# Graph layer: edge attention, random-feature linear attention and routed experts

A Trainium2 kernel in raw Bass, and a series of changes to it. Each change is traced through the code, then its result is given.

The kernel handles 6250 nodes as 50 tiles of 125 rows, taken in 25 groups of two tiles. In the first phase the sync queue loads x, the vector queue normalises it with square roots taken by the scalar queue, and the tensor queue transposes it and forms per-head logits in PSUM bank 4. The call add_bias moves those logits into elr_sb and store_logits writes them to two DRAM tables. Later phases run random-feature attention, edge softmax and aggregation, gate balancing, and eight experts over routed rows. Each queue is hand-written with explicit semaphores; most loops run trip 0 as straight code and the other trips under Fori, and Steps counts a queue's waits on its own results.

## The inputs

The reference program's inputs, by name, type and shape:

~~~text
x: float32 [6250, 512]
src: int32 [100000]
dst: int32 [100000]
L0_gnn_W_src: float32 [512, 512]
L0_gnn_b_src: float32 [512]
L0_gnn_W_dst: float32 [512, 512]
L0_gnn_b_dst: float32 [512]
L0_gnn_W_val: float32 [512, 512]
L0_gnn_b_val: float32 [512]
L0_gnn_attn_l: float32 [8, 64]
L0_gnn_attn_r: float32 [8, 64]
L0_mix_Wq: float32 [512, 512]
L0_mix_Wk: float32 [512, 512]
L0_mix_Wv: float32 [512, 512]
L0_mix_Wo: float32 [512, 512]
L0_mix_omega_q: float32 [64, 64]
L0_mix_omega_k: float32 [64, 64]
L0_ffn_gate_w: float32 [1, 512, 8]
L0_ffn_experts: float32 [8, 512, 512]
~~~

## The kernel

This version passes the check below. Parts that the changes do not touch are left out, as marked.

~~~python
import concourse.bass as bass
from concourse import mybir
from contextlib import ExitStack
FP32 = mybir.dt.float32
INT32 = mybir.dt.int32
BF16 = mybir.dt.bfloat16
ALU = mybir.AluOpType
ACT = mybir.ActivationFunctionType
AX = mybir.AxisListType
N, D = 6250, 512
E = 100000
H, F = 8, 64
P = 125
T = N // P
ET = E // P
KC = D // 128
GT = 2 * P
G = N // GT
C = H // 2
NCH = 16
CL = E // NCH
CT = CL // P
X = 8
CAP = N // X
SLOT = 112
XT = 7
XR = SLOT * XT
ROWS = X * XR
RING = 16
NF = 5
HR = 10
TOPS = 25
MIDS = ET // TOPS
TB = 4
NB = -(-CT // TB)
EPS_LN = 1e-5
EPS_PHI = 1e-8
FCLAMP = 50.0
FAR = -1.0e30
BITS = 30
SINK = 8
SCALE = F ** -0.5
class Steps:
    def __init__(self, eng, sem, passed=None):
        self.passed = passed
        self.eng, self.sem, self.base, self.n, self.i, self.per = eng, sem, 0, 0, 0, 0
    def loop(self, i, per):
        if self.per == 0:
            self.base += self.n
        self.n, self.i, self.per = 0, i, per
    def end(self, trips):
        assert self.n == self.per, (self.n, self.per)
        self.base, self.n, self.i, self.per = self.base + trips * self.per, 0, 0, 0
    def done(self, ins, apart=False):
        self.n += 1
        ins.then_inc(self.sem, 1)
        self.eng.wait_ge(self.sem, self.i * self.per + self.base + self.n)
        if apart:
            self.eng.sem_inc(self.passed, 1)
def trips(eng, n, trip):
    trip(0)
    with eng.Fori(1, n) as i:
        trip(i)
# ... lines 64 to 74 left out
def rev(a):
    return a[:, ::-1]
def gps_layer(nc, x, srcT, dstT, dst, W_src, b_src, W_dst, b_dst, W_val, b_val, attn_l, attn_r,
              Wq, Wk, Wv, Wo, omega_q, omega_k, gate_w, experts, out):
    ctx = ExitStack()
    with ctx:
        def sb(name, shape, dt=FP32):
            return ctx.enter_context(nc.sbuf_tensor(name, shape, dt))
        def sem(name):
            return ctx.enter_context(nc.semaphore(name))
        def dram(name, shape):
            return nc.dram_tensor(name, shape, FP32, kind="Internal").ap()
# ... lines 87 to 105 left out
        EW = R2[0:P, 0:ET * H].rearrange("p (t h) -> p t h", h=H)
        WS = [R2[:, 6400 + 2048 * i:8448 + 2048 * i].rearrange("p (k n) -> p k n", k=KC) for i in range(4)]
# ... lines 108 to 110 left out
        ELP = R2[0:P, 0:ET * H].rearrange("p (g c h) -> p g c h", c=NCH, h=H)
# ... lines 112 to 139 left out
        gw = sb("gw", [128, KC, X])
        eps = sb("eps", [128, 1])
        kvb = R1[:, 25000:25512].rearrange("p (c n) -> p c n", c=C)
        kob = R1[:, 25512:26024].rearrange("p (c n) -> p c n", c=C)
        kvacc = sb("kvacc", [128, 2, 258])
        hi_tab = sb("hi_tab", [1, T + 1], INT32)
        work = sb("work", [128, 6400])
        pring = work[0:P, 6072:6072 + 2 * HR * H].rearrange("p (a n) -> p a n", a=2)
        def wk(a, n):
            return work[:, a:a + n]
        x_in = [wk(1024 * b, 1024).rearrange("p (j n) -> p j n", j=2) for b in range(2)]
        xn = [wk(2048 + 1024 * b, 1024).rearrange("p (j n) -> p j n", j=2) for b in range(2)]
        elr_sb = wk(4096, 32).rearrange("p (j n) -> p j n", j=2)
        st6 = wk(4128, 12).rearrange("p (j n) -> p j n", j=2)
        mv = wk(4140, 4).rearrange("p (j n) -> p j n", j=2)
        std = wk(4144, 2)
        rstd = wk(4146, 2)
        xT1 = [wk(4200 + 1000 * b, 1000) for b in range(2)]
        xT13 = [a_.rearrange("p (k n) -> p k n", k=KC) for a_ in xT1]
        xT = [wk(1000 * b, 1000).rearrange("p (k n) -> p k n", k=KC) for b in range(2)]
        ts = wk(2000, 1000)
        ts3 = ts.rearrange("p (k n) -> p k n", k=KC)
        ts2 = wk(3000, 1000)
        ts23 = ts2.rearrange("p (k n) -> p k n", k=KC)
        phi = wk(4000, 1024).rearrange("p (j n) -> p j n", j=2)
# ... lines 165 to 195 left out
        sm = sb("sm", [P, 8, X])
        smi = sb("smi", [P, 4, X], INT32)
        xs = [R1[0:SLOT, D * s:D * (s + 1)] for s in range(2)]
        xsT = [R1[:, 1024 + 448 * s:1472 + 448 * s] for s in range(2)]
        ys = [R1[0:SLOT, 2048 + D * s:2560 + D * s] for s in range(2)]
        yg = [R1[0:P, 3072 + D * s:3584 + D * s] for s in range(NF)]
        xf = [R1[0:P, 3072 + D * (NF + s):3584 + D * (NF + s)] for s in range(NF)]
        ps = ctx.enter_context(nc.psum_tensor("ps", [128, 8, 512], FP32))
        def two(b, rows=128):
            return ps[0:rows, b:b + 2, 0:500]
        def chunk(b, k, lo, n, rows=128):
            return ps[0:rows, b + k // 2, (k % 2) * GT + lo:(k % 2) * GT + lo + n]
        names = """elr_params omega_params xn_ready xnT_ready elr_ready elr_written idx_loaded val_params proj_params
            consts_ready row_ready er_back elr_psum v_psum vg_read lq_psum wo_loaded er_started ert_loaded
            xm_ready wo_psum attn_ready dst_loaded ends_ready ends_written segmax_ready sp_passed xm_back
            x1_ready x1_kept xn2_ready block_summed experts_loaded scattered xs_transposed y_ready out_ready
            pool_step pool_passed tops_loaded node_ready looked_up starts_moved chunk_er logits_kept iota_ready
            zero_written weights_kept tile_free vals_ready slots_ready xn2_kept onehot_free acc_free welr_ready
            xn_transposed v_ones fq_read kt_psum lq_read vg_psum v_copied fk_read fk_psum kt_copied qt_psum
            phi_ready kv_added kv_psum qt_copied fq_psum kvb_ready phiq_ready qkv_psum seg_t_psum negdst_ready
            f_psum cmp_ready hi_psum weights_ready weights_psum hi_ready msg_ready onehot_ready xT6_ready
            gate_read gate_psum xn2_transposed col_ready col_psum cnt_ready cnt_psum pre_ready pre_psum
            xsT_copied y_psum act_step var_ready std_ready kexp_done qexp_done el_t_copied dst_read er_t_copied
            shifted dve_step dve_passed dve_misc""".split()
        S = {n: sem(n) for n in names}
        x_loaded = [sem(f"x_loaded{b}") for b in range(2)]
        xT_kept = [sem(f"xT_kept{b}") for b in range(2)]
        xT_loaded = [sem(f"xT_loaded{b}") for b in range(2)]
        val_written = [sem(f"val_written{j}") for j in range(2)]
        xm_in = [sem(f"xm_in{j}") for j in range(2)]
        xm_out = [sem(f"xm_out{j}") for j in range(2)]
        logits_in = [sem(f"logits_in{h_}") for h_ in range(2)]
        gathered = [sem(f"gathered{q}") for q in range(4)]
        xs_loaded = [sem(f"xs_loaded{s}") for s in range(2)]
        y_out = [sem(f"y_out{s}") for s in range(2)]
        yg_loaded = [sem(f"yg_loaded{s}") for s in range(NF)]
        xf_loaded = [sem(f"xf_loaded{s}") for s in range(NF)]
        out_done = [sem(f"out_done{s}") for s in range(NF)]
        def rows(tab, t):
            return tab[bass.ds(t * P, P), :]
        block = ctx.enter_context(nc.Block())
        @block.sync
        def _(sp_):
            eng = sp_
            wv4 = "(k p) n -> p k n"
            eng.dma_start(s_wsrc, W_src.rearrange(wv4, p=128)).then_inc(S["elr_params"], 16)
            eng.dma_start(s_wdst, W_dst.rearrange(wv4, p=128)).then_inc(S["elr_params"], 16)
            for d_, a_ in ((s_al, attn_l.rearrange("h f -> (h f)")), (s_ar, attn_r.rearrange("h f -> (h f)")),
                           (s_bs, b_src), (s_bd, b_dst)):
                eng.dma_start(d_, a_.partition_broadcast(128)).then_inc(S["elr_params"], 16)
            with nc.allow_non_contiguous_dma(reason="small"):
                eng.dma_start(gw[:, :, :], gate_w.rearrange("o (k p) e -> p (o k) e", p=128)).then_inc(S["omega_params"], 16)
            def load_x(g, b, used):
                if used is not None:
                    eng.wait_ge(S["xn_ready"], used)
                for j in range(2):
                    eng.dma_start(x_in[b][0:P, j, :], rows(x, 2 * g + j)).then_inc(x_loaded[b], 16)
            def keep_xT(g, b):
                eng.wait_ge(S["xnT_ready"], g + 1)
                eng.dma_start(xnT_all[:, :, bass.ds(g * GT, GT)], xT13[b]).then_inc(xT_kept[b], 16)
            el_v = el_tab.rearrange("(t p) h -> p t h", p=P)
            er_v = er_tab.rearrange("(t p) h -> p t h", p=P)
            def store_logits(g):
                eng.wait_ge(S["elr_ready"], g + 1)
                eng.dma_start(el_v[:, bass.ds(2 * g, 2), :], elr_sb[0:P, :, 0:H]).then_inc(S["elr_written"], 16)
                eng.dma_start(er_v[:, bass.ds(2 * g, 2), :], elr_sb[0:P, :, H:2 * H]).then_inc(S["elr_written"], 16)
            load_x(0, 0, None)
            def trip(i):
                load_x(2 * i + 1, 1, 4 * i)
                keep_xT(2 * i, 0)
                if not isinstance(i, int):
                    store_logits(2 * i - 1)
                load_x(2 * i + 2, 0, 4 * i + 2)
                keep_xT(2 * i + 1, 1)
                store_logits(2 * i)
            trip(0)
            eng.dma_start(src_i[:, :], srcT).then_inc(S["idx_loaded"], 16)
            eng.dma_start(dst_i[:, :], dstT).then_inc(S["idx_loaded"], 16)
            eng.dma_start(bval[:, :], b_val.partition_broadcast(P)).then_inc(S["val_params"], 16)
            eng.dma_start(w_vg, W_val.rearrange(wv4, p=128)).then_inc(S["val_params"], 16)
            for w_, m_ in ((w_k, Wk), (w_v, Wv), (w_q, Wq)):
                eng.dma_start(w_, m_.rearrange(wv4, p=128)).then_inc(S["proj_params"], 16)
            eng.wait_ge(S["consts_ready"], 1)
            for o_, m_ in ((omk, omega_k), (omq, omega_q)):
                for r in range(2):
                    eng.dma_start(o_[F * r:F * r + F, F * r:F * r + F], m_).then_inc(S["omega_params"], 16)
            with nc.allow_non_contiguous_dma(reason="32-byte rows"):
                with eng.Fori(1, G // 2) as i:
                    trip(i)
                keep_xT(G - 1, 0)
                store_logits(G - 2)
                store_logits(G - 1)
                eng.wait_ge(S["elr_written"], 32 * G)
                eng.wait_ge(S["row_ready"], 4)
                eng.dma_start(look[:, 0:T * H].rearrange("p (t h) -> p t h", h=H), er_v).then_inc(S["er_back"], 16)
                eng.dma_start(smi[0:NCH, 0, 0:1], dst.rearrange("(c r) -> c r", c=NCH)[:, 0:1]).then_inc(S["er_back"], 16)
            for b in range(2):
                eng.wait_ge(xT_kept[b], 16 * (G // 2 + 1 - b))
            eng.wait_ge(S["elr_psum"], G)
            eng.wait_ge(S["elr_written"], 32 * G)
            def load_xT(g, b, used):
                if used is not None:
                    eng.wait_ge(S["v_psum"], used)
                eng.dma_start(xT[b], xnT_all[:, :, bass.ds(g * GT, GT)]).then_inc(xT_loaded[b], 16)
            def store_val(g, b):
                for j in range(2):
                    eng.wait_ge(S["vg_read"], 2 * g + j + 1)
                    eng.dma_start(rows(val_tab, 2 * g + j), vout[:, j, :]).then_inc(val_written[j], 16)
            load_xT(0, 0, None)
            def trip(i):
                load_xT(2 * i + 1, 1, 4 * i)
                store_val(2 * i, 0)
                load_xT(2 * i + 2, 0, 4 * i + 2)
                store_val(2 * i + 1, 1)
            trips(eng, G // 2, trip)
            store_val(G - 1, 0)
            eng.wait_ge(S["lq_psum"], G)
            eng.dma_start(w_o, Wo.rearrange(wv4, p=128)).then_inc(S["wo_loaded"], 16)
            for j in range(2):
                eng.wait_ge(val_written[j], 16 * G)
            eng.wait_ge(S["er_started"], 16 * (T + 1))
            eng.dma_start(R2[0:P, 8448:8448 + ET * H], er_starts.rearrange("(p r) h -> p (r h)", p=P)).then_inc(S["ert_loaded"], 16)
            def trip(g):
                for j in range(2):
                    eng.wait_ge(xm_out[j], 16 * g)
                    eng.dma_start(xm[0:P, j, :], rows(x, 2 * g + j)).then_inc(xm_in[j], 16)
                for j in range(2):
                    eng.wait_ge(S["xm_ready"], 2 * g + j + 1)
                    eng.dma_start(rows(xm_tab, 2 * g + j), xm[0:P, j, :]).then_inc(xm_out[j], 16)
            trips(eng, G, trip)
            for j in range(2):
                eng.wait_ge(xm_out[j], 16 * G)
            eng.wait_ge(S["wo_psum"], 2 * G)
            eng.wait_ge(S["attn_ready"], G)
            for c in range(NCH):
                eng.dma_start(scan_m[H * c:H * c + H, :].bitcast(INT32), dst[c * CL:(c + 1) * CL].partition_broadcast(H)).then_inc(S["dst_loaded"], 16)
            eng.wait_ge(S["ends_ready"], 1)
            eng.dma_start(ends_tab, ends).then_inc(S["ends_written"], 16)
            eng.wait_ge(S["ends_written"], 16)
            with nc.allow_non_contiguous_dma(reason="ends of chunks"):
                for c in range(NCH):
                    eng.dma_start(cand[H * c:H * c + H, :, :], ends_tab.rearrange("(k h) c -> h k c", h=H)).then_inc(S["ends_written"], 16)
            eng.wait_ge(S["segmax_ready"], 1)
            def hold(sem_, value):
                eng.wait_ge(sem_, value)
                eng.sem_inc(S["sp_passed"], 1)
            def load_xm(t):
                hold(S["xm_back"], 16 * t)
                eng.dma_start(xmb[0:P, bass.ds(t % 2, 1), :].rearrange("p a n -> p (a n)"), rows(xm_tab, t)).then_inc(S["xm_back"], 16)
            def store_x1(t):
                hold(S["x1_ready"], t + 1)
                hold(S["x1_kept"], 16 * t)
                eng.dma_start(rows(x1_tab, t), xmb[0:P, bass.ds(t % 2, 1), :].rearrange("p a n -> p (a n)")).then_inc(S["x1_kept"], 16)
            load_xm(0)
            load_xm(1)
# ... lines 351 to 356 left out
            store_x1(T - 1)
            eng.wait_ge(S["block_summed"], T)
            for e_ in range(X):
                eng.dma_start(exp_w[:, e_, :, :], experts[e_].rearrange(wv4, p=128)).then_inc(S["experts_loaded"], 16)
            eng.wait_ge(S["scattered"], 16 * T)
            def load_xs(n, s, used):
                if used is not None:
                    eng.wait_ge(S["xs_transposed"], used)
                eng.dma_start(xs[s], xs_tab[bass.ds(n * SLOT, SLOT), :]).then_inc(xs_loaded[s], 16)
            def store_y(n, s):
                eng.wait_ge(S["y_ready"], n + 1)
                eng.dma_start(y_tab[bass.ds(n * SLOT, SLOT), :], ys[s]).then_inc(y_out[s], 16)
            NT = X * XT
            load_xs(0, 0, None)
            def trip(i):
                load_xs(2 * i + 1, 1, 2 * i)
                store_y(2 * i, 0)
                load_xs(2 * i + 2, 0, 2 * i + 1)
                store_y(2 * i + 1, 1)
# ... lines 376 to 378 left out
            store_y(NT - 1, 1)
            eng.wait_ge(S["x1_kept"], 16 * T)
            def trip(i):
                for s in range(NF):
                    eng.wait_ge(out_done[s], 16 * i)
                    eng.dma_start(xf[s], rows(x1_tab, NF * i + s)).then_inc(xf_loaded[s], 16)
                for s in range(NF):
                    eng.wait_ge(S["out_ready"], NF * i + s + 1)
                    eng.dma_start(rows(out, NF * i + s), xf[s]).then_inc(out_done[s], 16)
            trips(eng, T // NF, trip)
# ... lines 389 to 391 left out
        def _(eng):
# ... lines 393 to 410 left out
            node, start, nxt = noff[:, :], tb[0][:, :], tb[1][:, :]
            eng.dma_start(tops, dstT[0, :].partition_broadcast(P)).then_inc(S["tops_loaded"], 16)
            st.done(eng.memset(look, 0.0))
            eng.dma_start(er_starts.rearrange("(p r) h -> p (r h)", p=P), look).then_inc(S["tops_loaded"], 16)
            st.done(eng.iota(node, pattern=[[P, T]], base=0, channel_multiplier=1, allow_small_or_imprecise_dtypes=True))
            st.done(eng.memset(nxt, float(E)))
            st.done(eng.iota(cthr, pattern=[[CL, NCH - 1]], base=CL, channel_multiplier=0, allow_small_or_imprecise_dtypes=True))
            eng.sem_inc(S["node_ready"], 1)
            for n, tab_ in enumerate((dstT[0:1, :].rearrange("o (a b) -> (o a) b", b=MIDS), dst.rearrange("(a b) -> a b", b=P))):
                w_ = tab_.shape[1]
                eng.wait_ge(S["row_ready"], n + 1)
                for t in range(T):
                    eng.indirect_dma_start(out=look[:, w_ * t:w_ * t + w_].bitcast(INT32), out_offset=None, in_=tab_,
# ... lines 424 to 443 left out
            BC = CT // HR
# ... lines 445 to 451 left out
            def keep_logits(i, b):
                g0 = (b % BC) * HR
                st.done(eng.tensor_copy(ELP[:, g0:g0 + HR, bass.ds(2 * i + b // BC, 1), :].rearrange("p g c h -> p g (c h)"),
                                        pring[:, b % 2, :].rearrange("p (g h) -> p g h", h=H)))
            def trip(i):
                for b in range(2 * BC):
                    if b >= 2 or not isinstance(i, int):
                        eng.wait_ge(logits_in[b % 2], 16 * HR * (BC * i + b // 2))
                        keep_logits(i, b - 2)
                    gather_logits(i, b)
# ... lines 462 to 493 left out
            def report(q, n):
                eng.wait_ge(gathered[q], 64 * n)
                eng.sem_inc(S["vals_ready"], 4)
            def trip(i):
                eng.dma_start(rows(xs_tab, i), zb).then_inc(S["zero_written"], 16)
                st.loop(i, 4)
                for q in range(4):
                    quarter(i, q)
                    if q >= 2:
                        report(q - 2, i + 1)
                    elif not isinstance(i, int):
                        report(q + 2, i)
# ... lines 506 to 517 left out
            NT = X * XT
# ... lines 519 to 527 left out
        def _(pe):
# ... lines 529 to 531 left out
            def mm(o, l, r, start=True, stop=True):
                return pe.matmul(o, l, r, start=start, stop=stop)
# ... lines 534 to 553 left out
            def trip(i):
                turn(2 * i, 0, 2 * i - 1)
                logits(2 * i - 1, 1)
                turn(2 * i + 1, 1, 2 * i)
                logits(2 * i, 0)
# ... lines 559 to 616 left out
            def trip(i):
                group(2 * i, 0, i)
                group(2 * i + 1, 1, i)
# ... lines 620 to 631 left out
            def output(g):
                pe.wait_ge(S["attn_ready"], g + 1)
                pe.wait_ge(S["xm_ready"], 2 * g)
                for j in range(2):
                    for c in range(C):
                        last = mm(ps[0:P, 4 + j, :], attnT3[:, c, j * P:j * P + P], w_o[:, c, :], c == 0, c == C - 1)
                    last.then_inc(S["wo_psum"], 1)
            attention(0)
            attention(1)
# ... lines 641 to 644 left out
            output(G - 1)
            pe.wait_ge(S["logits_kept"], 1)
            pe.wait_ge(S["ert_loaded"], 16)
            for first, tab_, b0, copied in ((0, ELP, 0, "el_t_copied"), (NB, ert, 2, "er_t_copied")):
                for k in range(NB):
# ... lines 650 to 655 left out
            pe.wait_ge(S["negdst_ready"], 1)
            pe.wait_ge(S["iota_ready"], 1)
            mm(ps[0:T, 4, 0:ET // 2], ones[0:1, 0:T], negdst[0:1, :].rearrange("p (u s) -> p u s", s=2)[:, :, 0]).then_inc(S["f_psum"], 1)
            pe.wait_ge(S["cmp_ready"], 1)
# ... lines 660 to 693 left out
            def gates(t):
                pe.wait_ge(S["xT6_ready"], t + 1)
                pe.wait_ge(S["gate_read"], t)
                for k in range(KC):
                    last = mm(ps[0:P, 6, 0:X], xT63[:, k, :], gw[:, k, :], k == 0, k == KC - 1)
                last.then_inc(S["gate_psum"], 1)
            def turn_xn2(t):
                pe.wait_ge(S["xn2_ready"], t + 1)
                pe.wait_ge(S["xT6_ready"], t)
                for k in range(KC):
                    last = pe.transpose(ps[:, 4, k * P:k * P + P], xn2b[0:P, 128 * k:128 * k + 128], ident[0:P, 0:P])
                last.then_inc(S["xn2_transposed"], 1)
# ... lines 706 to 713 left out
            def trip(i):
                pe.wait_ge(S["col_ready"], i + 1)
                mm(ps[0:P, 0, 0:X], ones[0:P, 0:P], sm[:, 0, :]).then_inc(S["col_psum"], 1)
            trips(pe, SINK, trip)
            def trip(i):
                pe.wait_ge(S["cnt_ready"], i + 1)
                mm(ps[0:P, 1, 0:X], ones[0:P, 0:P], sm[:, 1, :]).then_inc(S["cnt_psum"], 1)
            trips(pe, BITS + 1, trip)
            for r in range(2):
                pe.wait_ge(S["pre_ready"], r + 1)
                mm(ps[0:P, 2, 0:T * X], before[0:P, 0:P], win)
                mm(ps[0:P, 3, 0:T * X], ones[0:P, 0:P], win).then_inc(S["pre_psum"], 1)
            pe.wait_ge(S["experts_loaded"], 16 * X)
            def routed(n, s, e_):
                pe.wait_ge(xs_loaded[s], 16 * (n // 2 + 1))
                pe.wait_ge(S["xsT_copied"], n)
                for k in range(KC):
                    last = pe.transpose(ps[:, 4 + s, k * SLOT:k * SLOT + SLOT], xs[s][:, 128 * k:128 * k + 128], ident[0:SLOT, 0:SLOT])
                last.then_inc(S["xs_transposed"], 1)
                pe.wait_ge(S["xsT_copied"], n + 1)
                pe.wait_ge(S["y_ready"], n)
                for k in range(KC):
                    last = mm(ps[0:SLOT, 6 + s, :], xsT[s][:, k * SLOT:k * SLOT + SLOT],
                              exp_w[:, bass.ds(e_, 1), k, :].rearrange("p a n -> p (a n)"), k == 0, k == KC - 1)
                last.then_inc(S["y_psum"], 1)
            def trip(i):
                for m in range(2 * XT):
                    routed(i * 2 * XT + m, m % 2, 2 * i + m // XT)
            trips(pe, X // 2, trip)
        @block.scalar
        def _(act):
            st = Steps(act, S["act_step"])
            fn = act.activation
            act.wait_ge(S["consts_ready"], 2)
            def deviation(g):
                for j in range(2):
                    act.wait_ge(S["var_ready"], 2 * g + j + 1)
                    fn(std[0:P, j:j + 1], mv[0:P, j, 1:2], ACT.Sqrt, bias=eps[0:P, :]).then_inc(S["std_ready"], 1)
            def copy_xT(g, b, kept):
                act.wait_ge(S["xn_transposed"], 2 * g + 2)
                if kept is not None:
                    act.wait_ge(xT_kept[b], 16 * kept)
                    act.wait_ge(S["elr_psum"], 2 * kept - 1 + b)
                fn(xT1[b], two(2 * b), ACT.Copy).then_inc(S["xnT_ready"], 1)
            deviation(0)
            deviation(1)
            copy_xT(0, 0, None)
            deviation(2)
            copy_xT(1, 1, None)
            with act.Fori(1, G // 2) as i:
                deviation(2 * i + 1)
                copy_xT(2 * i, 0, i)
                deviation(2 * i + 2)
                copy_xT(2 * i + 1, 1, i)
            copy_xT(G - 1, 0, G // 2)
            act.wait_ge(S["elr_written"], 32 * G)
            for b in range(2):
                act.wait_ge(xT_kept[b], 16 * (G // 2 + 1 - b))
            def group(g):
                act.wait_ge(S["kt_psum"], g + 1)
                act.wait_ge(S["phiq_ready"], g)
                fn(ts, two(0), ACT.Copy, scale=SCALE).then_inc(S["kt_copied"], 1)
                fn(ts2, two(0), ACT.Square, scale=SCALE).then_inc(S["kt_copied"], 1)
                def v_copy(j):
                    act.wait_ge(S["v_psum"], 2 * g + j + 1)
                    act.wait_ge(S["kv_psum"], g)
                    fn(vext[0:P, j, :, 0:128], ps[0:P, 3, :].rearrange("p (c n) -> p c n", c=C), ACT.Copy).then_inc(S["v_copied"], 1)
                v_copy(0)
                for j in range(2):
                    act.wait_ge(S["fk_read"], 4 * g + 2 * j + 2)
                    fn(phi[0:P, j, :], phi[0:P, j, :], ACT.Exp).then_inc(S["kexp_done"], 1)
                    fn(nk[0:P, j, :], nk[0:P, j, :], ACT.Exp, scale=-0.5).then_inc(S["kexp_done"], 1)
                act.wait_ge(S["qt_psum"], g + 1)
                act.wait_ge(S["fk_psum"], 2 * g + 2)
                fn(ts, two(0), ACT.Copy, scale=SCALE).then_inc(S["qt_copied"], 1)
                fn(ts2, two(0), ACT.Square, scale=SCALE).then_inc(S["qt_copied"], 1)
                v_copy(1)
                act.wait_ge(S["fq_read"], g + 1)
                fn(ts, ts, ACT.Exp).then_inc(S["qexp_done"], 1)
                act.wait_ge(S["lq_read"], g + 1)
                fn(ts2, ts2, ACT.Exp, scale=-0.5).then_inc(S["qexp_done"], 1)
            def trip(g):
                group(g)
# ... lines 797 to 807 left out
            for k in range(NB):
                act.wait_ge(S["shifted"], k + 1)
                x_ = scan_x[:, TB * k * P:min(TB * k * P + TB * P, CL)]
                fn(x_, x_, ACT.Exp).then_inc(S["weights_ready"], 1)
            act.wait_ge(S["iota_ready"], 1)
            act.wait_ge(S["hi_ready"], 1)
            def onehots(u, c):
# ... lines 815 to 831 left out
            def copy_sums(c, hi):
                act.wait_ge(S["onehot_free"], 2 * (hi + c) + 2 + 2)
                a = c % 2
                fn(acc[:, bass.ds(c, 1), :].rearrange("p a n -> p (a n)"), ps[0:P, bass.ds(2 * a, 1), :].rearrange("p a n -> p (a n)"), ACT.Copy)\
                    .then_inc(S["block_summed"], 1)
                fn(accd[:, bass.ds(c, 1), :].rearrange("p a n -> p (a n)"), ps[0:P, bass.ds(2 * a + 1, 1), 0:H].rearrange("p a n -> p (a n)"), ACT.Copy)\
                    .then_inc(S["acc_free"], 1)
            def deviation2(t):
                act.wait_ge(S["var_ready"], T + t + 1)
                fn(std[0:P, 0:1], mv[0:P, 0, 1:2], ACT.Sqrt, bias=eps[0:P, :]).then_inc(S["std_ready"], 1)
            def copy_xn2(t):
                act.wait_ge(S["xn2_transposed"], t + 1)
                act.wait_ge(S["gate_psum"], t)
                fn(xT6, ps[:, 4, 0:500], ACT.Copy).then_inc(S["xT6_ready"], 1)
                fn(acc[:, bass.ds(t, 1), :].rearrange("p a n -> p (a n)"), xn2b[0:P, :], ACT.Copy).then_inc(S["xn2_kept"], 1)
# ... lines 847 to 856 left out
            def trip(i):
                for s in range(2):
                    n = 2 * i + s
                    act.wait_ge(S["xs_transposed"], n + 1)
                    act.wait_ge(S["y_psum"], n)
                    fn(xsT[s], ps[:, 4 + s, 0:KC * SLOT], ACT.Copy).then_inc(S["xsT_copied"], 1)
            trips(act, X * XT // 2, trip)
        @block.vector
        def _(v):
            st = Steps(v, S["dve_step"], S["dve_passed"])
            v.wait_ge(S["elr_params"], 96)
            for w_, a_, o_ in ((s_wsrc, s_al, 0), (s_wdst, s_ar, H)):
                st.done(v.tensor_tensor(out=s_prod, in0=w_, in1=a_.unsqueeze(1).to_broadcast([128, KC, D]), op=ALU.mult))
# ... lines 870 to 872 left out
                st.done(v.tensor_reduce(out=belr[:, o_:o_ + H], in_=b_[0:P, :].rearrange("p (h f) -> p h f", h=H), axis=AX.X, op=ALU.add))
            v.sem_inc(S["welr_ready"], 1)
            def norm(g, b, u):
                v.wait_ge(x_loaded[b], 32 * (u + 1))
                for j in range(2):
                    st.done(v.bn_stats(out=st6[0:P, j, :], in_=x_in[b][0:P, j, :]), apart=True)
                    v.bn_aggr(out=mv[0:P, j, :], in_=st6[0:P, j, :]).then_inc(S["var_ready"], 1)
                for j in range(2):
                    v.wait_ge(S["std_ready"], 2 * g + j + 1)
                    st.done(v.reciprocal(rstd[0:P, j:j + 1], std[0:P, j:j + 1]))
                    v.tensor_scalar(xn[b][0:P, j, :], x_in[b][0:P, j, :], mv[0:P, j, 0:1], rstd[0:P, j:j + 1], ALU.subtract, ALU.mult)\
                        .then_inc(S["xn_ready"], 1)
            def add_bias(g):
                v.wait_ge(S["elr_psum"], g + 1)
                v.wait_ge(S["elr_written"], 32 * g)
                v.tensor_tensor(out=elr_sb[0:P, :, :], in0=ps[0:P, 4, 0:32].rearrange("p (j n) -> p j n", j=2),
                                in1=belr[:, :].unsqueeze(1).to_broadcast([P, 2, 2 * H]), op=ALU.add).then_inc(S["elr_ready"], 1)
            def trip(i):
                st.loop(i, 8)
                for b in range(2):
                    v.wait_ge(S["xn_transposed"], 4 * i)
                    norm(2 * i + b, b, i)
                    if b == 1 or not isinstance(i, int):
                        add_bias(2 * i + b - 1)
            node, start, nxt, tmp = noff[:, :], tb[0][:, :], tb[1][:, :], tb[2][:, :]
            def below(row, n, out_):
                l3 = look[:, 0:T * n].rearrange("p (t n) -> p t n", n=n)
                st.done(v.tensor_tensor(out=l3, in0=row, in1=node.unsqueeze(2).to_broadcast([P, T, n]), op=ALU.is_lt))
                st.done(v.tensor_reduce(out=out_, in_=l3, axis=AX.X, op=ALU.add))
            def look_at(n):
                return look[:, 0:T * n].bitcast(INT32).rearrange("p (t n) -> p t n", n=n)
            def first_top():
                v.wait_ge(S["node_ready"], 1)
                v.wait_ge(S["tops_loaded"], 32)
                top_row = tops.rearrange("p (a b) -> p a b", b=MIDS)[:, :, 0]
                below(top_row.unsqueeze(1).to_broadcast([P, T, TOPS]), TOPS, start)
                st.done(v.tensor_scalar(start, start, -1.0, 0.0, ALU.add, ALU.max))
                st.done(v.tensor_copy(slot_g[:, :], start))
                v.sem_inc(S["row_ready"], 1)
            def first_tile():
                v.wait_ge(S["looked_up"], 16 * T)
                below(look_at(MIDS), MIDS, tmp)
                st.done(v.scalar_tensor_tensor(out=start, in0=start, scalar=float(MIDS), in1=tmp, op0=ALU.mult, op1=ALU.add))
                st.done(v.tensor_scalar(start, start, -1.0, 0.0, ALU.add, ALU.max))
                st.done(v.tensor_copy(slot_g[:, :], start))
                v.sem_inc(S["row_ready"], 1)
            def first_edge():
                v.wait_ge(S["looked_up"], 32 * T)
                below(look_at(P), P, tmp)
                st.done(v.scalar_tensor_tensor(out=start, in0=start, scalar=float(P), in1=tmp, op0=ALU.mult, op1=ALU.add))
                v.sem_inc(S["row_ready"], 1)
            def first_row():
                c3 = look[:, 0:T * (NCH - 1)].rearrange("p (t n) -> p t n", n=NCH - 1)
                st.done(v.tensor_tensor(out=c3, in0=start.unsqueeze(2).to_broadcast([P, T, NCH - 1]),
                                        in1=cthr.unsqueeze(1).to_broadcast([P, T, NCH - 1]), op=ALU.is_ge))
                st.done(v.tensor_reduce(out=tmp, in_=c3, axis=AX.X, op=ALU.add))
                v.wait_ge(S["starts_moved"], 48)
                st.done(v.tensor_tensor(out=nxt, in0=start, in1=nxt, op=ALU.is_lt))
                st.done(v.tensor_scalar(start, start, float(NCH), float(-E), ALU.mult, ALU.add))
                st.done(v.scalar_tensor_tensor(out=start, in0=tmp, scalar=float(1 - NCH * CL), in1=start, op0=ALU.mult, op1=ALU.add))
                st.done(v.tensor_tensor(out=start, in0=start, in1=nxt, op=ALU.mult))
                st.done(v.tensor_scalar(slot_s[:, :], start, float(E), None, ALU.add))
                v.sem_inc(S["row_ready"], 1)
            trip(0)
            st.end(1)
            first_top()
            for step_, lo_, hi_ in ((first_tile, 1, 5), (first_edge, 5, 9), (first_row, 9, G // 2)):
                st.n -= 8 * lo_
                with v.Fori(lo_, hi_) as i:
                    trip(i)
                st.end(hi_)
                step_()
            v.wait_ge(S["xn_transposed"], 2 * G - 2)
            norm(G - 1, 0, G // 2)
            add_bias(G - 2)
            add_bias(G - 1)
            v.wait_ge(S["elr_written"], 32 * G)
            v.wait_ge(S["elr_psum"], G)
            for b in range(2):
                v.wait_ge(xT_kept[b], 16 * (G // 2 + 1 - b))
            v.memset(vext[:, :, :, 128:129], 1.0).then_inc(S["v_ones"], 1)
            v.wait_ge(S["val_params"], 32)
            v.wait_ge(S["consts_ready"], 2)
            def trip(g):
                st.loop(g, 3)
                def values(j):
                    v.wait_ge(S["vg_psum"], 2 * g + j + 1)
                    v.wait_ge(val_written[j], 16 * g)
                    v.tensor_tensor(out=vout[:, j, :], in0=ps[0:P, 2, :], in1=bval[:, :], op=ALU.add).then_inc(S["vg_read"], 1)
                values(0)
                for j in range(2):
                    v.wait_ge(S["fk_psum"], 2 * g + j + 1)
                    v.wait_ge(S["kv_psum"], g)
                    v.tensor_scalar(phi[0:P, j, :], ps[0:P, 4, :], FCLAMP, None, ALU.min).then_inc(S["fk_read"], 1)
                    v.tensor_scalar(nk[0:P, j, :], ps[0:P, 7, 0:H], EPS_PHI * EPS_PHI, None, ALU.max).then_inc(S["fk_read"], 1)
                for j in range(2):
                    v.wait_ge(S["kexp_done"], 4 * g + 2 * j + 2)
                    st.done(v.tensor_scalar(nk[0:P, j, :], nk[0:P, j, :], EPS_PHI, None, ALU.max))
                    p3 = phi[0:P, j, :].rearrange("p (h m) -> p h m", h=H)
                    v.tensor_tensor(out=p3, in0=p3, in1=nk[0:P, j, :].unsqueeze(2).to_broadcast([P, H, F]), op=ALU.mult)\
                        .then_inc(S["phi_ready"], 1)
                values(1)
                v.wait_ge(S["kv_psum"], g + 1)
                v.wait_ge(S["kv_added"], g)
                v.tensor_tensor(out=kvacc[:, :, :], in0=kvacc[:, :, :], in1=ps[:, 5:7, 0:258], op=ALU.add).then_inc(S["kv_added"], 1)
                v.wait_ge(S["fq_psum"], g + 1)
                v.tensor_scalar(ts, two(0), FCLAMP, None, ALU.min).then_inc(S["fq_read"], 1)
                v.wait_ge(S["lq_psum"], g + 1)
                v.tensor_scalar(ts2, two(2), EPS_PHI * EPS_PHI, None, ALU.max).then_inc(S["lq_read"], 1)
                v.wait_ge(S["qexp_done"], 2 * g + 2)
                st.done(v.tensor_scalar(ts2, ts2, EPS_PHI, None, ALU.max))
                v.tensor_tensor(out=xnT_all[:, :, bass.ds(g * GT, GT)], in0=ts3, in1=ts23, op=ALU.mult).then_inc(S["phiq_ready"], 1)
# ... lines 985 to 994 left out
            def divide(g):
                v.wait_ge(S["qkv_psum"], g + 1)
                st.done(v.reciprocal(rq.rearrange("p (b n) -> p b n", b=2), two(2)))
                v.wait_ge(S["wo_psum"], 2 * g)
                v.tensor_tensor(out=attnT.rearrange("p (b n) -> p b n", b=2), in0=two(0), in1=rq.rearrange("p (b n) -> p b n", b=2), op=ALU.mult)\
                    .then_inc(S["attn_ready"], 1)
            def add_x(g):
                for j in range(2):
                    v.wait_ge(S["wo_psum"], 2 * g + j + 1)
                    v.wait_ge(xm_in[j], 16 * (g + 1))
                    v.tensor_tensor(out=xm[0:P, j, :], in0=xm[0:P, j, :], in1=ps[0:P, 4 + j, :], op=ALU.add).then_inc(S["xm_ready"], 1)
            divide(0)
            st.n -= 1
# ... lines 1008 to 1012 left out
            add_x(G - 1)
            v.wait_ge(S["idx_loaded"], 32)
            st.done(v.tensor_scalar(negdst[:, :], dst_i[:, :], -1.0, None, ALU.mult))
            v.sem_inc(S["negdst_ready"], 1)
            v.wait_ge(S["dst_loaded"], 16 * NCH)
            st.done(v.tensor_copy(scan_d, scan_m.bitcast(INT32)))
            v.sem_inc(S["dst_read"], 1)
# ... lines 1020 to 1033 left out
            v.wait_ge(S["f_psum"], 1)
            v.wait_ge(S["iota_ready"], 1)
            st.done(v.tensor_scalar(cmp[0:T, :], ps[0:T, 4, 0:ET // 2], thr[0:T, :], 0.0, ALU.add, ALU.is_gt))
            st.done(v.tensor_reduce(out=cnt[0:T, 0:1], in_=cmp[0:T, :], axis=AX.X, op=ALU.add))
# ... lines 1038 to 1042 left out
            v.sem_inc(S["hi_ready"], 1)
            v.wait_ge(S["ends_written"], 16 * (NCH + 1))
            cd = cand.rearrange("p k (a b) -> p (k a) b", b=2)
            for side, edge in ((0, scan_d[:, 0:1]), (1, scan_d[:, CL - 1:CL])):
# ... lines 1047 to 1075 left out
            def read_gates(t):
                v.wait_ge(S["gate_psum"], t + 1)
                v.tensor_scalar(gK[:, bass.ds(t * X, X)], ps[0:P, 6, 0:X], 1e-10, None, ALU.max).then_inc(S["gate_read"], 1)
            def slot_of(t):
                return xmb[0:P, bass.ds(t % 2, 1), :].rearrange("p a n -> p (a n)")
# ... lines 1081 to 1114 left out
            def te(a_):
                return a_.rearrange("p (t e) -> p t e", e=X)
            def et(a_):
                return a_.rearrange("p (t e) -> p e t", e=X)
            def over_t(a_):
                return a_.unsqueeze(1).to_broadcast([P, T, X])
            def over_e(a_):
                return a_.unsqueeze(2).to_broadcast([P, T, X])
# ... lines 1123 to 1125 left out
            def trip(i):
                st.loop(i, 6)
                st.done(v.tensor_tensor(out=te(gB), in0=te(gK), in1=over_e(sa[:, :]), op=ALU.mult))
                st.done(v.tensor_reduce(out=sm[:, 0, :], in_=et(gB), axis=AX.X, op=ALU.add))
                v.sem_inc(S["col_ready"], 1)
                v.wait_ge(S["col_psum"], i + 1)
                st.done(v.reciprocal(sm[:, 2, :], ps[0:P, 0, 0:X]))
                st.done(v.tensor_tensor(out=te(gB), in0=te(gK), in1=over_t(sm[:, 2, :]), op=ALU.mult))
                st.done(v.tensor_reduce(out=sr[:, :], in_=te(gB), axis=AX.X, op=ALU.add))
                st.done(v.reciprocal(sa[:, :], sr[:, :]))
# ... lines 1136 to 1141 left out
            def trip(i):
                st.loop(i, 6)
                st.done(v.tensor_tensor(out=trial, in0=cur, in1=bit, op=ALU.bitwise_or))
                st.done(v.tensor_tensor(out=te(sel), in0=te(gA), in1=over_t(trial.bitcast(FP32)), op=ALU.is_ge))
                st.done(v.tensor_reduce(out=sm[:, 1, :], in_=et(sel), axis=AX.X, op=ALU.add))
                v.sem_inc(S["cnt_ready"], 1)
                v.wait_ge(S["cnt_psum"], i + 1)
                st.done(v.scalar_tensor_tensor(out=hit, in0=ps[0:P, 1, 0:X], scalar=float(CAP), in1=bit, op0=ALU.is_ge, op1=ALU.mult))
                st.done(v.tensor_tensor(out=cur, in0=cur, in1=hit, op=ALU.bitwise_or))
                st.done(v.tensor_scalar(bit, bit, 0.5, None, ALU.mult))
# ... lines 1152 to 1192 left out
            def trip(i):
                for s in range(2):
                    n = 2 * i + s
                    v.wait_ge(S["y_psum"], n + 1)
                    v.wait_ge(y_out[s], 16 * i)
                    v.tensor_copy(ys[s], ps[0:SLOT, 6 + s, :]).then_inc(S["y_ready"], 1)
            trips(v, X * XT // 2, trip)
            def trip(i):
                for s in range(NF):
                    v.wait_ge(yg_loaded[s], 16 * (i + 1))
                    v.wait_ge(xf_loaded[s], 16 * (i + 1))
                    v.scalar_tensor_tensor(out=xf[s], in0=yg[s], scalar=rcnt[:, bass.ds(NF * i + s, 1)], in1=xf[s], op0=ALU.mult, op1=ALU.add)\
                        .then_inc(S["out_ready"], 1)
            trips(v, T // NF, trip)
_INS = ["x", "srcT", "dstT", "dst", "L0_gnn_W_src", "L0_gnn_b_src", "L0_gnn_W_dst", "L0_gnn_b_dst", "L0_gnn_W_val", "L0_gnn_b_val",
        "L0_gnn_attn_l", "L0_gnn_attn_r", "L0_mix_Wq", "L0_mix_Wk", "L0_mix_Wv", "L0_mix_Wo", "L0_mix_omega_q", "L0_mix_omega_k",
        "L0_ffn_gate_w", "L0_ffn_experts"]
def kernel(**inputs):
# ... lines 1211 to 1219 left out
    for name in _INS:
        a = _np.ascontiguousarray(laid[name])
        arrays[f"in_{name}_dram"] = a
        args.append(nc.dram_tensor(f"in_{name}_dram", a.shape, _mybir.dt.from_np(a.dtype), kind="ExternalInput").ap())
    args.append(nc.dram_tensor("out_0_dram", (N, D), _mybir.dt.float32, kind="ExternalOutput").ap())
# ... lines 1225 to 1228 left out
~~~

## The check

Each version is built for the chip and then run in the instruction-level simulator with its race detector on. The run must end, and the outputs must be finite and agree with the reference within bounds. A version can fail by a data race (a PSUM bank conflict among them), a semaphore race, a deadlock, NaN or inf, wrong values, a read of memory that it has not written, or a refusal by the build. The simulator fills memory that was never written with NaN and refuses most reads of bytes that still belong to an earlier tile.

## Change 1, to the kernel above

~~~diff
--- before.py
+++ after.py
@@ -264,10 +264,11 @@
                 load_x(2 * i + 1, 1, 4 * i)
                 keep_xT(2 * i, 0)
                 if not isinstance(i, int):
-                    store_logits(2 * i - 1)
+                    store_logits(2 * i - 2)
                 load_x(2 * i + 2, 0, 4 * i + 2)
                 keep_xT(2 * i + 1, 1)
-                store_logits(2 * i)
+                if not isinstance(i, int):
+                    store_logits(2 * i - 1)
             trip(0)
             eng.dma_start(src_i[:, :], srcT).then_inc(S["idx_loaded"], 16)
             eng.dma_start(dst_i[:, :], dstT).then_inc(S["idx_loaded"], 16)
@@ -283,8 +284,8 @@
                 with eng.Fori(1, G // 2) as i:
                     trip(i)
                 keep_xT(G - 1, 0)
-                store_logits(G - 2)
-                store_logits(G - 1)
+                for g in range(G - 3, G):
+                    store_logits(g)
                 eng.wait_ge(S["elr_written"], 32 * G)
                 eng.wait_ge(S["row_ready"], 4)
                 eng.dma_start(look[:, 0:T * H].rearrange("p (t h) -> p t h", h=H), er_v).then_inc(S["er_back"], 16)
@@ -892,8 +893,8 @@
                 for b in range(2):
                     v.wait_ge(S["xn_transposed"], 4 * i)
                     norm(2 * i + b, b, i)
-                    if b == 1 or not isinstance(i, int):
-                        add_bias(2 * i + b - 1)
+                    if not isinstance(i, int) or i > 0:
+                        add_bias(2 * i + b - 2)
             node, start, nxt, tmp = noff[:, :], tb[0][:, :], tb[1][:, :], tb[2][:, :]
             def below(row, n, out_):
                 l3 = look[:, 0:T * n].rearrange("p (t n) -> p t n", n=n)
@@ -936,7 +937,7 @@
             trip(0)
             st.end(1)
             first_top()
-            for step_, lo_, hi_ in ((first_tile, 1, 5), (first_edge, 5, 9), (first_row, 9, G // 2)):
+            for step_, lo_, hi_ in ((first_tile, 1, 6), (first_edge, 6, 11), (first_row, 11, G // 2)):
                 st.n -= 8 * lo_
                 with v.Fori(lo_, hi_) as i:
                     trip(i)
@@ -944,8 +945,8 @@
                 step_()
             v.wait_ge(S["xn_transposed"], 2 * G - 2)
             norm(G - 1, 0, G // 2)
-            add_bias(G - 2)
-            add_bias(G - 1)
+            for g in range(G - 3, G):
+                add_bias(g)
             v.wait_ge(S["elr_written"], 32 * G)
             v.wait_ge(S["elr_psum"], G)
             for b in range(2):
~~~

The change moves store_logits and add_bias one group later in their loops, has three groups finished after each loop, and shifts the bounds of first_tile, first_edge and first_row. Two things are to be checked: whether the waits on elr_ready, elr_written and var_ready form no cycle among the sync, scalar and vector queues, and whether loops and tails treat every group once.

Vector trip i now runs norm(2i), add_bias(2i-2), norm(2i+1), add_bias(2i-1). On the sync queue keep_xT(2i) needs copy_xT(2i), behind deviation(2i+1) and so norm(2i+1). The call ahead of that norm, add_bias(2i-2), needs `elr_written` for stores up to group 2i-3, all issued by the end of sync trip i-1. keep_xT(2i+1) leads through deviation(2i+2) and norm(2i+2) to add_bias(2i-1), whose newest needed store, 2i-2, is issued before that keep_xT.

In turn, store_logits(2i-2) awaits `elr_ready` from add_bias(2i-2), behind norm(2i), loaded in trip i-1. store_logits(2i-1) awaits add_bias(2i-1), behind norm(2i+1), loaded first in trip i. In the kernel above add_bias(g), for g below 24, already runs right after norm(g+1), so its wait on `elr_psum` needs no later norm, and here no add_bias comes earlier than there. After the loops keep_xT(24) needs norm(24) and, through copy_xT, `elr_psum` 23, while add_bias(22) needs stores up to group 21, issued by the end of sync trip 11. Each of these waits points to earlier work, so these queues form no cycle.

The guard `not isinstance(i, int) or i > 0` rejects the integer 0. Bounds 1, 6, 11 and 12 adjoin, so trips 1 to 11 treat groups 0 to 21, and both `range(G - 3, G)` tails treat 22, 23 and 24. That is 25 stores and `elr_written` 800. Each trip keeps eight `st.done` calls, so `st.n -= 8 * lo_` still fits.

Verdict: it passes the check.

Result: the version passed the check.

## Change 2, to the kernel above

~~~diff
--- before.py
+++ after.py
@@ -892,8 +892,8 @@
                 for b in range(2):
                     v.wait_ge(S["xn_transposed"], 4 * i)
                     norm(2 * i + b, b, i)
-                    if b == 1 or not isinstance(i, int):
-                        add_bias(2 * i + b - 1)
+                    if not isinstance(i, int):
+                        add_bias(2 * i + b - 2)
             node, start, nxt, tmp = noff[:, :], tb[0][:, :], tb[1][:, :], tb[2][:, :]
             def below(row, n, out_):
                 l3 = look[:, 0:T * n].rearrange("p (t n) -> p t n", n=n)
~~~

The vector engine's trip now calls add_bias(2 * i + b - 2) for both values of b inside Fori and not at all in trip(0). Two things are to be checked: whether the loop and the two calls after it run add_bias for every group that store_logits waits for through elr_ready, and whether store_logits never holds back a load_x that an awaited add_bias needs.

The vector loops cover i = 1 to 11, so `add_bias(2 * i + b - 2)` runs for groups 0 to 21, and trip(0) runs none. The two calls afterwards are `add_bias(G - 2)` and `add_bias(G - 1)`, groups 23 and 24. Group 22 has no call: 24 increments of `elr_ready` exist, while store_logits(24) waits for 25.

On the sync queue store_logits(2i-1) stands before load_x(2i+2) and awaits add_bias(2i-1), which needs only x up to group 2i+1, loaded first in that trip. store_logits(2i) ends the trip and awaits add_bias(2i), behind norm(2i+2), whose load_x came earlier in the same trip. This place holds, so the loops advance to the end.

There `elr_ready` is 22. The last call of sync trip 11, store_logits(22), waits for 23. The next increment is add_bias(23), which waits for `elr_psum` 24 and for `elr_written` 32 * 23 = 736. Stores 0 to 21 give 704, and the missing 32 come from store_logits(22). Whatever `elr_psum` reaches, add_bias(23) needs store_logits(22), and store_logits(22) needs add_bias(23): a deadlock.

Verdict: it deadlocks.

Result: the version deadlocked.

~~~text
DeadlockException: Deadlock detected!
simulate(): machine quiescent with 37 timeline(s) still parked — deadlock:
  Core 0: DVE waits for PE, PE waits for DVE.
  The program has branches, so an instruction said to be still to come may never run.
  Core 0: DVE is stuck at I-5941 (EventSemaphore, just before kernel.py:888): elr_psum (Sem112) is 23 and must be >= 24. PE I-2760 (Matmult, kernel.py:533) would add 1, but comes 7 instructions after I-2753, where PE is stuck; 1 more instruction would add to it.
  Core 0: PE is stuck at I-2753 (Matmult, kernel.py:533): elr_ready 
~~~

## Change 3, to the kernel above

~~~diff
--- before.py
+++ after.py
@@ -936,7 +936,10 @@
             trip(0)
             st.end(1)
             first_top()
-            for step_, lo_, hi_ in ((first_tile, 1, 5), (first_edge, 5, 9), (first_row, 9, G // 2)):
+            st.n -= 8
+            trip(1)
+            st.end(2)
+            for step_, lo_, hi_ in ((first_tile, 2, 6), (first_edge, 6, 11), (first_row, 11, G // 2)):
                 st.n -= 8 * lo_
                 with v.Fori(lo_, hi_) as i:
                     trip(i)
~~~

The change runs the vector engine's trip(1) as straight code after first_top and starts the Fori loops at 2, with new bounds for first_tile, first_edge and first_row. Two things are to be checked: whether st.n -= 8 and st.end(2) keep the waits on dve_step equal to its increments, and whether trip called with the integer 1 runs add_bias for each group due there.

Each `trip` makes eight `st.done` calls: two on bn_stats and two on reciprocal in each of two norms. first_top makes four, so `st.n -= 8` leaves -4. `st.loop(i, 8)` folds -4 into the base, and with i = 1 the waits run from 5 to 12 steps past trip(0), equal to the increments. `st.end(2)` adds 16, so the base stands 16 - 4 = 12 past trip(0), which is 4 + 8. Bounds 2, 6, 11 and 12 adjoin, so this place holds.

The guard inside trip is `if b == 1 or not isinstance(i, int):`. For the integer 1 it is false at b = 0, so add_bias(1) is never issued; at b = 1 the call is add_bias(2). Only add_bias(0) has run by then, and `elr_ready` is 1.

add_bias(2) waits for `elr_psum` 3 and for `elr_written` 32 * 2 = 64. store_logits(0) supplies 32. The other 32 come from store_logits(1), which waits for `elr_ready` 2. The second increment of `elr_ready` is add_bias(2) itself. Whatever `elr_psum` reaches, that call waits for the store and the store waits for that call, so the queues stop.

Verdict: it deadlocks.

Result: the version deadlocked.

~~~text
DeadlockException: Deadlock detected!
simulate(): machine quiescent with 38 timeline(s) still parked — deadlock:
  Core 0: PE waits for DVE, DVE waits for PE.
  The program has branches, so an instruction said to be still to come may never run.
  Core 0: PE is stuck at I-2730 (Matmult, kernel.py:533): elr_ready (Sem104) is 1 and must be >= 2. DVE I-5636 (TensorTensor, kernel.py:888)
~~~
